# A change to a kernel

A Trainium2 kernel in raw Bass. Each change is traced through the code before it is run; then its result is given, and at the end why.

## The inputs

From the reference program:

~~~python
kernel_name = 'mk_xattn_ffn_d1_seqx_r8_46d9ff'
~~~

The reference program's inputs, by name, type and shape:

~~~text
x: float32 [64, 64, 128]
ctx_2048: float32 [64, 64, 256]
mask_BxS2_fk1: float32 [64, 64]
L0_xattn_W_src: float32 [256, 256]
L0_xattn_b_src: float32 [256]
L0_xattn_W_tgt: float32 [128, 128]
L0_xattn_b_tgt: float32 [128]
L0_xattn_W_out: float32 [128, 256]
L0_xattn_b_out: float32 [128]
L0_ffn_w_gate: float32 [352, 128]
L0_ffn_w_up: float32 [352, 128]
L0_ffn_w_down: float32 [128, 352]
~~~

## The kernel

This version passes the check below. Parts that the changes do not touch are left out, as marked.

~~~python
from contextlib import ExitStack
import concourse.bass as bass
from concourse import mybir
F32 = mybir.dt.float32
BF16 = mybir.dt.bfloat16
ALU = mybir.AluOpType
ACT = mybir.ActivationFunctionType
AX = mybir.AxisListType
P = 128
B, S, D = 64, 64, 128
C = 256
I = 352
H, HD = 8, 16
BLK = 16
TILES = 4
GT = TILES * P
NG = B * S // GT
PAIRS = H // 2
IP = 384
# ... lines 20 to 32 stand in the diff
    for k in range(2):
        step(k // 2, k % 2)
    with eng.Fori(1, NG // 2) as h:
        for par in range(2):
            step(h, par)
    for k in range(NG, NG + 2):
        step(k // 2, k % 2)
def run_lagged(eng, step, after_first=None):
    step(0, 0)
    if after_first:
        after_first()
    for k in range(1, 3):
        step(k // 2, k % 2)
    with eng.Fori(1, NG // 2 - 1) as h:
        step(h, 1)
        step(h + 1, 0)
    for k in range(NG - 1, NG + 3):
# ... lines 50 to 56 stand in the diff
        def bank(name):
            return ctx.enter_context(nc.psum_tensor(name, [P, 512], F32))
        def sem(name):
            return ctx.enter_context(nc.semaphore(name))
        def sems(name, n=2):
            return [sem(f"{name}{i}") for i in range(n)]
        ident = sb("ident", [P, P])
        sel = sb("sel", [2, 2, S], BF16)
        minus_half = sb("minus_half", [P, TILES])
# ... lines 66 to 75 stand in the diff
        xq_all = sb("xq_all", [P, NG * TILES, D])
        cT = [sb(f"cT{s}", [P, 2, GT]) for s in range(2)]
        mask_bc = [sb(f"mask_bc{s}", [P, GT]) for s in range(2)]
        mask_b = [sb(f"mask_b{s}", [2, TILES, S]) for s in range(2)]
        neg_mask = [sb(f"neg_mask{s}", [2, TILES, S], BF16) for s in range(2)]
        st1, mv1 = sb("st1", [P, TILES, 6]), sb("mv1", [P, TILES, 2])
        ve1, rs1 = sb("ve1", [P, TILES]), sb("rs1", [P, TILES])
        xn = sb("xn", [P, TILES, D])
        xnT = [sb(f"xnT{s}", [P, GT]) for s in range(2)]
        q_m = [sb(f"q_m{s}", [P, GT]) for s in range(2)]
        kf = [sb(f"kf{s}", [P, GT]) for s in range(2)]
        k_bd = [sb(f"k_bd{s}", [P, H, GT]) for s in range(2)]
        val = [sb(f"val{s}", [P, TILES, 2, PAIRS, 2 * HD]) for s in range(2)]
        mx = [sb(f"mx{i}", [P, H]) for i in range(2)]
        neg_mx = [sb(f"neg_mx{i}", [P, H]) for i in range(2)]
        prob = [sb(f"prob{j}", [P, H * S]) for j in range(TILES)]
        den = [sb(f"den{i}", [P, H]) for i in range(2)]
        rden = [sb(f"rden{i}", [P, H]) for i in range(2)]
        probT = [sb(f"probT{i}", [P, PAIRS, P]) for i in range(2)]
        updT = sb("updT", [P, GT])
# ... lines 96 to 108 stand in the diff
        ah = [sb(f"ah{i}", [P, I]) for i in range(2)]
        uh = [sb(f"uh{i}", [P, I]) for i in range(2)]
        rh = [sb(f"rh{i}", [P, I]) for i in range(2)]
# ... lines 112 to 119 stand in the diff
        g_bank, u_bank, ht_bank, t_bank, d_bank = banks[0:2], banks[2:4], banks[4:6], banks[6], banks[7]
        held = {n: sem(f"held_{n}") for n in ("sp", "pool", "dve")}
# ... lines 122 to 128 stand in the diff
            sem(n) for n in ("stat1", "aggr1", "var1", "rstd1", "xn_ok", "xb_ok", "nm_ok"))
# ... lines 130 to 141 stand in the diff
        out_tiles = out.rearrange("(n p) d -> p n d", p=P)
        cT_halves = ctxT.rearrange("(c p) t -> p c t", p=P)
        mask_tiles = mask.rearrange("(n b) s -> b n s", b=2)
        def tiles(g, n=TILES, j=0):
# ... lines 146 to 148 left out
        def _(sp):
            def load(h, par):
                g, s = h * 2 + par, par
                if past(g - 1):
                    sp.wait_ge(xn_ok, g - 1)
                    sp.sem_inc(held["sp"], 1)
                sp.dma_start(x_all[:, tiles(g), :], x_tiles[:, tiles(g), :]).then_inc(ld_x[s], 16)
                if past(g - 1):
                    sp.wait_ge(pe_v, g - 1)
                    sp.sem_inc(held["sp"], 1)
                if past(g - 1):
                    sp.wait_ge(pe_k, g - 1)
                    sp.sem_inc(held["sp"], 1)
                sp.dma_start(cT[s][:, :, :], cT_halves[:, :, bass.ds(g * GT, GT)]).then_inc(ld_c[s], 16)
                if past(g - 1):
                    sp.wait_ge(qm_ok, g - 1)
                    sp.sem_inc(held["sp"], 1)
                if past(g - 1):
                    sp.wait_ge(nm_ok, g - 1)
                    sp.sem_inc(held["sp"], 1)
                sp.dma_start(mask_bc[s][:, :],
                             mask_rows[:, bass.ds(g * GT, GT)].to_broadcast([P, GT])).then_inc(ld_m[s], 16)
                sp.dma_start(mask_b[s][:, :, :], mask_tiles[:, tiles(g), :]).then_inc(ld_m[s], 16)
            def spread_k(h, par):
                g, s = h * 2 + par, par
                sp.wait_ge(kf_ok, g + 1)
                sp.sem_inc(held["sp"], 1)
# ... lines 176 to 181 stand in the diff
                sp.dma_start(dst, src).then_inc(s, 16)
# ... lines 183 to 200 stand in the diff
                    if not isinstance(g1, int) or g1 + 1 < NG:
                        load_next(h, par)
                    spread_k(h, par)
            def load_next(h, par):
                load(h + par, 1 - par)
            for k in range(2):
                attn_step(0, k)
            with sp.Fori(1, NG // 2 - 1) as h:
                for par in range(2):
                    attn_step(h, par)
            for k in range(NG - 2, NG):
                attn_step(k // 2, k % 2)
            def xq_load(h, par):
                g, s = h * 2 + par, par
                sp.wait_ge(xq_ok, g + 2)
                sp.sem_inc(held["sp"], 1)
                if past(g - 1):
                    sp.wait_ge(pe_T, g - 1)
                    sp.sem_inc(held["sp"], 1)
                sp.dma_start(xqs[s][:, :, :], xq_all[:, tiles(g), :]).then_inc(ld_q[s], 16)
            def store(h, par):
                g, s = h * 2 + par, par
                sp.wait_ge(yo_ok, g + 1)
                sp.sem_inc(held["sp"], 1)
                sp.dma_start(out_tiles[:, tiles(g), :], y_out[s][:, :, :]).then_inc(out_d[s], 16)
            for k in range(4):
                xq_load(k // 2, k % 2)
            with sp.Fori(2, NG // 2) as h:
# ... lines 229 to 231 left out
            for k in range(NG - 4, NG):
                store(k // 2, k % 2)
            for s in range(2):
                sp.wait_ge(out_d[s], 16 * (NG // 2) + 16)
        @block.gpsimd
        def _(pool):
            pool.sem_inc(y2_ok, 1)
            pool.sem_inc(xq_ok, 1)
            nc.gpsimd.memset(ident[:, :], 0.0).then_inc(c_zero, 1)
            nc.gpsimd.memset(sel[:, :, :], 0.0).then_inc(c_zero, 1)
            nc.gpsimd.memset(minus_half[:, :], -0.5).then_inc(c_zero, 1)
            pool.wait_ge(c_zero, 3)
            nc.gpsimd.affine_select(out=ident[:, :], in_=ident[:, :], compare_op=ALU.not_equal, fill=1.0,
# ... lines 245 to 259 stand in the diff
            def mask_rows_of(h, par):
                g, s = h * 2 + par, par
                pool.wait_ge(ld_m[s], (h + 1) * 32)
                if past((g - 1) * TILES):
                    pool.wait_ge(pe_sb, (g - 1) * TILES)
                pool.sem_inc(held["pool"], 1)
                nc.gpsimd.tensor_scalar(neg_mask[s][:, :, :], mask_b[s][:, :, :], BIG, -BIG,
                                        ALU.mult, ALU.add).then_inc(nm_ok, 1)
            def y_of(g):
                pool.wait_ge(iv2_ok, g + 1)
                if past(g):
                    pool.wait_ge(r2_ok, g + 1)
                nc.gpsimd.tensor_tensor(y2[:, :, :], xn2[:, :, :],
                                        iv2[:, :].unsqueeze(2).to_broadcast([P, TILES * NB_X, BLK]),
                                        ALU.mult).then_inc(y2_ok, 1)
            def xq_of(g):
                pool.wait_ge(r2_ok, g + 2)
                nc.gpsimd.tensor_tensor(xq_all[:, tiles(g), :].rearrange("p t (n k) -> p (t n) k", k=BLK),
                                        r2[:, :, :],
                                        sc2[:, :].unsqueeze(2).to_broadcast([P, TILES * NB_X, BLK]),
                                        ALU.mult).then_inc(xq_ok, 1)
            def normalise_probs(n, j):
                pool.wait_ge(rd_ok, n + 1)
                p3 = prob[j][:, :].rearrange("p (h s) -> p h s", h=H)
                nc.gpsimd.tensor_tensor(p3, p3, rden[j % 2][:, :].unsqueeze(2).to_broadcast([P, H, S]),
                                        ALU.mult).then_inc(pn_ok, 1)
            def attn_step(h, par):
                g1 = h * 2 + par
                g2, g4 = g1 - 1, g1 - 3
                for j in range(TILES):
                    if lagged(g2, g2 * TILES + j - 1):
                        normalise_probs(g2 * TILES + j - 1, (j - 1) % TILES)
                    if j == 0 and on(g4):
                        rstd(var2, ve2, rstd2, rs2, g4)
                    if j == 1 and on(g1 + 1):
                        rstd(var1, ve1, rstd1, rs1, g1 + 1)
                    if j == 1 and on(g1):
                        mask_rows_of(h, par)
                    if j == 2 and on(g4):
                        y_of(g4)
                    if j == 3 and on(g1 + 1):
# ... lines 301 to 309 stand in the diff
                    pool.wait_ge(rh_ok, n - 1)
                nc.gpsimd.tensor_tensor(yh[i][:, :].rearrange("p (n k) -> p n k", k=BLK),
                                        hh[i][:, :].rearrange("p (n k) -> p n k", k=BLK),
                                        ivh[i][:, :].unsqueeze(2).to_broadcast([P, NB_H, BLK]),
                                        ALU.mult).then_inc(yh_ok, 1)
            def hq_tile(n, j):
# ... lines 316 to 319 left out
                nc.gpsimd.tensor_tensor(hq[i][:, 0:I].rearrange("p (n k) -> p n k", k=BLK),
                                        rh[i][:, :].rearrange("p (n k) -> p n k", k=BLK),
                                        sch[j][:, :].unsqueeze(2).to_broadcast([P, NB_H, BLK]),
                                        ALU.mult).then_inc(hq_ok, 1)
# ... lines 324 to 333 left out
        def _(act):
            def xnT_evac(g, s):
                act.wait_ge(pe_xnT, g + 1)
                if past(g - 1):
# ... lines 338 to 347 stand in the diff
                    act.wait_ge(pe_av, (g - 1) * TILES)
                act.wait_ge(v_zero, 2)
                vp = w0[:, :].rearrange("r (t p e d) -> r t p e d", t=TILES, p=PAIRS, e=2)
                for b in range(2):
                    for e in range(2):
                        last = nc.scalar.copy(val[s][64 * e:64 * e + 64, :, b, :, HD * e:HD * (e + 1)],
                                              vp[64 * b:64 * b + 64, :, :, e, :])
                last.then_inc(v_sb, 1)
            def exp(n, j):
# ... lines 357 to 362 left out
                for hd in range(H):
                    last = nc.scalar.activation(prob[j][:, hd * S:(hd + 1) * S], sb_bank[i][:, hd * S:(hd + 1) * S],
                                                ACT.Exp, bias=neg_mx[i][:, hd:hd + 1], scale=float(HD) ** -0.5,
                                                accum_out=den[i][:, hd:hd + 1])
                last.then_inc(p_ok, 1)
            def updT_evac(g, s):
# ... lines 369 to 375 stand in the diff
                    act.wait_ge(pe_av, n - 1)
                nc.scalar.copy(probT[i][:, :, :].rearrange("p a t -> p (a t)"), pt_bank[i][:, :]).then_inc(pT_sb, 1)
            def y2_abs(g):
                act.wait_ge(y2_ok, g + 2)
# ... lines 380 to 386 stand in the diff
                for j in range(TILES):
                    if lagged(g2, g2 * TILES + j - 2):
                        probT_evac(g2 * TILES + j - 2, j % 2)
                    if on(g1) and j == 0:
                        xnT_evac(g1, par)
# ... lines 392 to 394 left out
                        exp(g2 * TILES + j, j)
                    if on(g1) and j == 0:
                        k_evac(g1, h, par)
                    if on(g1) and j == 2:
# ... lines 399 to 409 stand in the diff
                    act.wait_ge(pe_gu, (g - 1) * TILES)
                nc.scalar.copy(xqT[s][:, :], t_bank[:, :]).then_inc(xqT_sb, 1)
            def silu(n, i):
                act.wait_ge(pe_gu, n + 1)
                if past(n - 1):
                    act.wait_ge(h_ok, n - 1)
                nc.scalar.activation(sg[i][:, :], g_bank[i][:, 0:I], ACT.Silu).then_inc(sg_ok, 1)
            def h_abs(n, i):
                act.wait_ge(yh_ok, n + 1)
                if past(n - 1):
                    act.wait_ge(rh_ok, n - 1)
                nc.scalar.activation(ah[i][:, :], yh[i][:, :], ACT.Abs, scale=MAGIC).then_inc(ah_ok, 1)
            def hT_evac(n, i):
# ... lines 423 to 425 left out
                nc.scalar.copy(hT[i][:, :, :].rearrange("p c t -> p (c t)"), ht_bank[i][:, 0:IP]).then_inc(hT_sb, 1)
# ... lines 427 to 441 left out
            with act.Fori(1, NG // 2 - 1) as h:
                for par in range(2):
                    ffn_step(h, par)
            for k in range(NG - 2, NG + 1):
                ffn_step(k // 2, k % 2)
        @block.vector
# ... lines 448 to 455 stand in the diff
                    last = nc.vector.bn_stats(st[:, j, :], x_all[:, tiles(g, 1, j), :].rearrange("p a d -> p (a d)"))
                last.then_inc(ok, 1)
            def aggregate(g, st, mv, ve, st_ok, ag_ok, ok):
                dve.wait_ge(st_ok, g + 1)
                dve.sem_inc(held["dve"], 1)
                for j in range(TILES):
                    last = nc.vector.bn_aggr(mv[:, j, :], st[:, j, :])
                last.then_inc(ag_ok, 1)
                dve.wait_ge(ag_ok, g + 1)
                nc.vector.tensor_scalar(ve[:, :], mv[:, :, 1], EPS, None, ALU.add).then_inc(ok, 1)
            def normalise(g, mv, rs, rs_ok, dst, ok):
                dve.wait_ge(rs_ok, g + 1)
                for j in range(TILES):
                    last = nc.vector.tensor_scalar(dst(j), x_all[:, tiles(g, 1, j), :].rearrange("p a d -> p (a d)"),
                                                   mv[:, j, 0:1], rs[:, j:j + 1], ALU.subtract, ALU.mult)
                last.then_inc(ok, 1)
# ... lines 472 to 478 left out
                    dve.wait_ge(pe_xnT, g)
                normalise(g, mv1, rs1, rstd1, lambda j: xn[:, j, :], xn_ok)
            def q_masked(g, h, s):
                dve.wait_ge(pe_q, g + 1)
# ... lines 483 to 489 stand in the diff
                dve.wait_ge(xb_ok, g + 1)
                xs = x_all[:, tiles(g), :]
                nc.vector.tensor_tensor(xs, w0[:, :].rearrange("p (t d) -> p t d", t=TILES), xs, ALU.add).then_inc(x1_ok, 1)
            def x2_add(g):
                dve.wait_ge(pe_ou, g + 2)
                dve.wait_ge(x1_ok, g + 1)
                xs = x_all[:, tiles(g), :]
                nc.vector.tensor_tensor(xs, w1[:, :].rearrange("p (t d) -> p t d", t=TILES), xs, ALU.add).then_inc(x2_ok, 1)
            def row_max(n, i):
                dve.wait_ge(pe_sb, n + 1)
                nc.vector.tensor_reduce(mx[i][:, :], sb_bank[i][:, :].rearrange("p (h s) -> p h s", h=H),
                                        AX.X, ALU.max).then_inc(mx_ok, 1)
# ... lines 502 to 504 left out
                nc.vector.tensor_scalar(neg_mx[i][:, :], mx[i][:, :], -float(HD) ** -0.5, None, ALU.mult).then_inc(nmx_ok, 1)
            def row_sum(n, i):
# ... lines 507 to 509 left out
                nc.vector.reciprocal(rden[i][:, :], den[i][:, :]).then_inc(rd_ok, 1)
            def s3_scale(g):
                if past(g):
                    dve.wait_ge(y2_ok, g + 1)
                normalise(g, mv2, rs2, rstd2,
                          lambda j: xn2[:, j * NB_X:(j + 1) * NB_X, :].rearrange("p n k -> p (n k)"), xn2_ok)
                dve.wait_ge(xn2_ok, g + 1)
                nc.vector.tensor_reduce(am2[:, :], xn2[:, :, :], AX.X, ALU.max,
                                        apply_absolute_value=True).then_inc(am2_ok, 1)
# ... lines 519 to 529 stand in the diff
                    dve.wait_ge(r2_ok, g + 1)
                nc.vector.scalar_tensor_tensor(out=u2[:, :, :], in0=a2[:, :, :], scalar=FLOOR * MAGIC, in1=y2[:, :, :],
                                               op0=ALU.max, op1=ALU.add).then_inc(u2_ok, 1)
                dve.wait_ge(u2_ok, g + 1)
                if past(g):
# ... lines 535 to 565 stand in the diff
                for j in range(TILES):
                    n = g2 * TILES + j
                    if on(g2):
                        row_max(n, j % 2)
                    if lagged(g2, n - 1):
                        row_sum(n - 1, (j - 1) % 2)
                    if j == 0 and on(g1 + 1):
                        s0_stats(h + par, 1 - par)
                    if j == 1 and on(g1):
                        q_masked(g1, h, par)
                    if j == 1 and on(g4):
                        s3_scale(g4)
                    if j == 2 and on(g1 + 1):
                        s0_apply(g1 + 1)
                    if j == 3 and on(g4):
                        s3_round(g4)
                    if j == 3 and on(g1):
                        x1_add(g1)
                    if j == 3 and on(g3):
                        x2_add(g3)
                        s3_stats(g3)
            def s3_stats(g):
# ... lines 588 to 595 stand in the diff
                    dve.wait_ge(yh_ok, n - 1)
                nc.vector.tensor_tensor(hh[i][:, :], u_bank[i][:, 0:I], sg[i][:, :], ALU.mult).then_inc(h_ok, 1)
            def h_max(n, i):
                dve.wait_ge(h_ok, n + 1)
                nc.vector.tensor_reduce(amh[:, :], hh[i][:, :].rearrange("p (n k) -> p n k", k=BLK), AX.X, ALU.max,
                                        apply_absolute_value=True).then_inc(amh_ok, 1)
            def h_scales(n, j):
                i = j % 2
# ... lines 604 to 615 stand in the diff
                    dve.wait_ge(rh_ok, n - 1)
                nc.vector.scalar_tensor_tensor(out=uh[i][:, :], in0=ah[i][:, :], scalar=FLOOR * MAGIC, in1=yh[i][:, :],
                                               op0=ALU.max, op1=ALU.add).then_inc(uh_ok, 1)
            def h_round_down(n, i):
# ... lines 620 to 622 left out
                nc.vector.scalar_tensor_tensor(out=rh[i][:, :], in0=ah[i][:, :], scalar=FLOOR * MAGIC, in1=uh[i][:, :],
                                               op0=ALU.max, op1=ALU.subtract).then_inc(rh_ok, 1)
            def residual(h, par):
                g, s = h * 2 + par, par
                dve.wait_ge(pe_dn, (g + 1) * TILES)
                if not isinstance(h, int) or h > 0:
                    dve.wait_ge(out_d[s], h * 16 + 16)
                nc.vector.tensor_tensor(y_out[s][:, :, :], d_bank[:, :].rearrange("p (t d) -> p t d", t=TILES),
                                        x_all[:, tiles(g), :], ALU.add).then_inc(yo_ok, 1)
# ... lines 632 to 649 left out
        def _(pe):
            def xn_transpose(g):
                pe.wait_ge(xn_ok, g + 1)
                if past(g):
                    pe.wait_ge(x1_ok, g)
                for j in range(TILES):
# ... lines 656 to 661 stand in the diff
                for c in range(2):
                    last = nc.tensor.matmul(w1[:, :], wsT[:, c, 0:D], cT[s][:, c, :], start=(c == 0), stop=(c == 1))
                last.then_inc(pe_k, 1)
            def q_project(g, s):
                pe.wait_ge(xnT_sb, g + 1)
                nc.tensor.matmul(w0[:, :], wtT[:, :], xnT[s][:, :], start=True, stop=True).then_inc(pe_q, 1)
            def v_project(g, s):
                pe.wait_ge(qm_ok, g + 1)
                for j in range(TILES):
                    for c in range(2):
                        last = nc.tensor.matmul(w0[:, j * P:(j + 1) * P], cT[s][:, c, j * P:(j + 1) * P],
                                                wsT[:, c, D:2 * D], start=(c == 0), stop=(c == 1))
                last.then_inc(pe_v, 1)
            def out_x(g, s):
                pe.wait_ge(v_sb, g + 1)
                for j in range(TILES):
                    last = nc.tensor.matmul(w0[:, j * P:(j + 1) * P], xnT[s][:, j * P:(j + 1) * P], woT[:, 0, :],
                                            start=True, stop=True)
                last.then_inc(pe_ox, 1)
            def scores(g, h, j, s):
                n, i = g * TILES + j, j % 2
                if j == 0:
                    pe.wait_ge(qm_ok, g + 1)
                    pe.wait_ge(mv_k[s], 16 * H * h)
# ... lines 686 to 688 left out
                nc.tensor.matmul(sb_bank[i][:, :], sel[:, :, :].rearrange("r b s -> r (b s)"),
                                 neg_mask[s][:, j:j + 1, :].to_broadcast([2, H, S]), start=True, stop=False,
                                 skip_group_check=True)
                for b in range(2):
                    t = slice(j * P + b * S, j * P + (b + 1) * S)
                    last = nc.tensor.matmul(sb_bank[i][64 * b:64 * b + 64, :], q_m[s][:, t], k_bd[s][:, :, t],
                                            start=False, stop=True, skip_group_check=True)
                last.then_inc(pe_sb, 1)
            def prob_transpose(n, j):
# ... lines 698 to 701 left out
                for p in range(PAIRS):
                    last = nc.tensor.transpose(pt_bank[i][:, p * P:(p + 1) * P], prob[j][:, p * P:(p + 1) * P], ident[:, :])
                last.then_inc(pe_pt, 1)
            def attend(n, g, j, s):
                pe.wait_ge(pT_sb, n + 1)
                pe.wait_ge(v_sb, g + 1)
                if j == 0 and past(g - 1):
                    pe.wait_ge(updT_sb, g - 1)
                for b in range(2):
                    for p in range(PAIRS):
                        last = nc.tensor.matmul(av_bank[s][32 * p:32 * p + 32, j * P + b * S:j * P + (b + 1) * S],
# ... lines 713 to 718 stand in the diff
                    pe.wait_ge(kf_ok, g + 3)
                if past(g):
                    pe.wait_ge(x2_ok, g + 1)
                for j in range(TILES):
                    last = nc.tensor.matmul(w1[:, j * P:(j + 1) * P], updT[:, j * P:(j + 1) * P], woT[:, 1, :],
                                            start=True, stop=True)
# ... lines 725 to 731 stand in the diff
                h2 = h + par
                for j in range(TILES):
                    n = g2 * TILES + j
                    gl, jl, sl = (g2, j - 2, 1 - par) if j >= 2 else (g3, j + 2, par)
# ... lines 736 to 739 left out
                    if on(g1):
                        if j == 0:
                            xn_transpose(g1)
                            k_project(g1, h, par)
                        if j == 1:
                            q_project(g1, par)
                        if j == 2:
                            v_project(g1, par)
                    if on(g1) and j == 3:
# ... lines 749 to 770 stand in the diff
                    pe.wait_ge(xqT_sb, g)
                for j in range(TILES):
                    last = nc.tensor.transpose(t_bank[:, j * P:(j + 1) * P], xqs[s][:, j, :], ident[:, :])
                last.then_inc(pe_T, 1)
            def gate_up(g, j, s):
                n, i = g * TILES + j, j % 2
                if j == 0:
                    pe.wait_ge(xqT_sb, g + 1)
                if past(n - 1):
                    pe.wait_ge(h_ok, n - 1)
                for c, b in enumerate((g_bank[i], u_bank[i])):
                    last = nc.tensor.matmul(b[:, 0:I], xqT[s][:, j * P:(j + 1) * P], guT[:, c, :],
                                            start=True, stop=True)
                last.then_inc(pe_gu, 1)
            def h_transpose(n, i):
# ... lines 786 to 788 left out
                for c in range(3):
                    last = nc.tensor.transpose(ht_bank[i][:, c * P:(c + 1) * P], hq[i][:, c * P:(c + 1) * P], ident[:, :])
                last.then_inc(pe_hT, 1)
            def down(n, g, j):
# ... lines 793 to 796 left out
                for c in range(3):
                    last = nc.tensor.matmul(d_bank[:, j * P:(j + 1) * P], hT[j % 2][:, c, :], wdT[:, c, :],
                                            start=(c == 0), stop=(c == 2))
                last.then_inc(pe_dn, 1)
            xq_transpose(0, 0, 0)
            pe.wait_ge(w_sb, 3)
# ... lines 803 to 816 left out
            with pe.Fori(1, NG // 2 - 1) as h:
                for par in range(2):
                    ffn_step(h, par)
            for k in range(NG - 2, NG + 1):
                ffn_step(k // 2, k % 2)
def lagged(g, n):
    return not isinstance(g, int) or 0 <= n < NG * TILES
def kernel(x, ctx_2048, mask_BxS2_fk1, L0_xattn_W_src, L0_xattn_b_src, L0_xattn_W_tgt, L0_xattn_b_tgt,
           L0_xattn_W_out, L0_xattn_b_out, L0_ffn_w_gate, L0_ffn_w_up, L0_ffn_w_down):
    import numpy as np
# ... lines 827 to 833 stand in the diff
        "ctxT": lay(np.asarray(ctx_2048).reshape(B * S, C).T),
# ... lines 835 to 843 stand in the diff
        "wu": lay(np.asarray(L0_ffn_w_up)),
        "wd": lay(np.asarray(L0_ffn_w_down)),
    }
    nc = bacc.Bacc("TRN2", target_bir_lowering=False, num_devices=1)
    args = [nc.dram_tensor(f"in_{n}", a.shape, mybir.dt.from_np(a.dtype), kind="ExternalInput").ap()
            for n, a in arrays.items()]
    out = nc.dram_tensor("out_y", (B * S, D), F32, kind="ExternalOutput").ap()
    xattn_ffn(nc, *args, out)
    r = run_bass_kernel_spmd(nc, [{f"in_{n}": a for n, a in arrays.items()}], core_ids=[0])
    return r.results[0]["out_y"].reshape(B, S, D)
~~~

## The check

Each version is built for the chip and then run in the instruction-level simulator with its race detector on. The run must end, and the outputs must be finite and agree with the reference within bounds. A version can fail by a data race, a semaphore race, a deadlock, NaN or inf, wrong values, a read of memory that it has not written, or a refusal by the build. The simulator fills memory that was never written with NaN and refuses most reads of bytes that still belong to an earlier tile.

## Change 1, to the kernel above

~~~diff
--- before.py
+++ after.py
@@ -20,13 +20,14 @@
 NB_X, NB_H = D // BLK, I // BLK
 WP = 88
 WR = I // WP
+WBLK = 2 * WR * NB_X
+WALL = WBLK + IP // BLK
 EPS = 1e-5
-U32 = mybir.dt.uint32
-NO_SIGN = 0x7FFFFFFF
 BIG = 1e30
 FLOOR = 1.0 + 2.0 ** -20
 MAGIC = 2.0 ** 22
-DOWN = 1.0 - 2.0 ** -22
+SIXTH_UP = (1.0 + 2.0 ** -22) / 6.0
+TINY, TINY_UP = 1e-12, 1e-12 * (1.0 + 2.0 ** -22)
 def past(value):
     return not isinstance(value, int) or value > 0
 def run_steps(eng, step):
@@ -50,7 +51,7 @@
         step(k // 2, k % 2)
 def on(g):
     return not isinstance(g, int) or 0 <= g < NG
-def xattn_ffn(nc, x, ctxT, mask, mask_rows, WsT, bs, WtT, bt, WoT, bo, wg, wu, wd, out):
+def xattn_ffn(nc, x, ctxT, mask, mask_rows, WsT, bkvq, WtT, WoT, bo, wg, wu, wd, out):
     with ExitStack() as ctx:
         def sb(name, shape, dt=F32):
             return ctx.enter_context(nc.sbuf_tensor(name, shape, dt))
@@ -66,10 +67,10 @@
         wsT = sb("wsT", [P, 2, 2 * D])
         wtT = sb("wtT", [P, D])
         woT = sb("woT", [P, 2, D])
-        b_k, b_v, b_q = sb("b_k", [P, 1]), sb("b_v", [P, 1]), sb("b_q", [P, 1])
+        b_kvq = sb("b_kvq", [P, 3])
+        b_k, b_v, b_q = (b_kvq[:, i:i + 1] for i in range(3))
         b_out = sb("b_out", [P, 1, D])
-        w_rows = sb("w_rows", [WP, 2 * WR, D])
-        wd_rows = sb("wd_rows", [P, IP])
+        w_all = sb("w_all", [P, WALL, BLK])
         guT = sb("guT", [P, 2, I])
         wdT = sb("wdT", [P, 3, D])
         x_all = sb("x_all", [P, NG * TILES, D])
@@ -96,13 +97,13 @@
         st2, mv2 = sb("st2", [P, TILES, 6]), sb("mv2", [P, TILES, 2])
         ve2, rs2 = sb("ve2", [P, TILES]), sb("rs2", [P, TILES])
         xn2 = sb("xn2", [P, TILES * NB_X, BLK])
-        am2, sc2, rc2, iv2 = (sb(n, [P, TILES * NB_X]) for n in ("am2", "sc2", "rc2", "iv2"))
+        am2, sc2, up2, iv2 = (sb(n, [P, TILES * NB_X]) for n in ("am2", "sc2", "up2", "iv2"))
         y2, a2, u2, r2 = (sb(n, [P, TILES * NB_X, BLK]) for n in ("y2", "a2", "u2", "r2"))
         xqs = [sb(f"xqs{s}", [P, TILES, D]) for s in range(2)]
         xqT = [sb(f"xqT{s}", [P, GT]) for s in range(2)]
         sg = [sb(f"sg{i}", [P, I]) for i in range(2)]
         hh = [sb(f"hh{i}", [P, I]) for i in range(2)]
-        amh, rch = sb("amh", [P, NB_H]), sb("rch", [P, NB_H])
+        amh, uph = sb("amh", [P, NB_H]), sb("uph", [P, NB_H])
         sch = [sb(f"sch{j}", [P, NB_H]) for j in range(TILES)]
         ivh = [sb(f"ivh{i}", [P, NB_H]) for i in range(2)]
         yh = [sb(f"yh{i}", [P, I]) for i in range(2)]
@@ -112,8 +113,9 @@
         hq = [sb(f"hq{i}", [P, IP]) for i in range(2)]
         hT = [sb(f"hT{i}", [P, 3, P]) for i in range(2)]
         y_out = [sb(f"y_out{s}", [P, TILES, D]) for s in range(2)]
-        wq_a, wq_y, wq_m = (sb(n, [P, 2 * WR * D]) for n in ("wq_a", "wq_y", "wq_m"))
-        wq_sc, wq_rc = sb("wq_sc", [P, 2 * WR * NB_X]), sb("wq_rc", [P, 2 * WR * NB_X])
+        wq_am, wq_nsc, wq_up, wq_iv = (sb(n, [P, WALL]) for n in ("wq_am", "wq_nsc", "wq_up", "wq_iv"))
+        wq_y, wq_a, wq_u, wq_r = (sb(n, [P, WALL, BLK]) for n in ("wq_y", "wq_a", "wq_u", "wq_r"))
+        warm = sb("warm", [P, TILES])
         banks = [bank(f"bank{i}") for i in range(8)]
         sb_bank, pt_bank, av_bank = banks[0:2], banks[2:4], banks[4:6]
         w0, w1 = banks[6], banks[7]
@@ -122,7 +124,9 @@
         ld_w, ld_fw, ld_x, ld_c, ld_m = sem("ld_w"), sem("ld_fw"), sems("ld_x"), sems("ld_c"), sems("ld_m")
         mv_k, ld_q, out_d = sems("mv_k"), sems("ld_q"), sems("out_d")
         c_zero, c_id, k_zero, v_zero = (sem(n) for n in ("c_zero", "c_id", "k_zero", "v_zero"))
-        fw_zero, w_step, w_t, w_sb = (sem(n) for n in ("fw_zero", "w_step", "w_t", "w_sb"))
+        fw_zero, w_zero, w_t, w_sb = (sem(n) for n in ("fw_zero", "w_zero", "w_t", "w_sb"))
+        wam_ok, wup_ok, wiv_ok, wy_ok, wa_ok, wu_ok, wr_ok, wq_ok = (
+            sem(n) for n in ("wam_ok", "wup_ok", "wiv_ok", "wy_ok", "wa_ok", "wu_ok", "wr_ok", "wq_ok"))
         pe_xnT, pe_k, pe_q, pe_v, pe_ox = (sem(n) for n in ("pe_xnT", "pe_k", "pe_q", "pe_v", "pe_ox"))
         pe_sb, pe_pt, pe_av, pe_ou = (sem(n) for n in ("pe_sb", "pe_pt", "pe_av", "pe_ou"))
         stat1, aggr1, var1, rstd1, xn_ok, xb_ok, nm_ok = (
@@ -130,12 +134,12 @@
         xnT_sb, kf_ok, qm_ok, v_sb, x1_ok = (sem(n) for n in ("xnT_sb", "kf_ok", "qm_ok", "v_sb", "x1_ok"))
         mx_ok, nmx_ok, p_ok, rd_ok, pn_ok, pT_sb, updT_sb, x2_ok = (
             sem(n) for n in ("mx_ok", "nmx_ok", "p_ok", "rd_ok", "pn_ok", "pT_sb", "updT_sb", "x2_ok"))
-        stat2, aggr2, var2, rstd2, xn2_ok, am2_ok, sc2_ok, rc2_ok, iv2_ok, y2_ok, a2_ok, u2_ok, r2_ok, xq_ok = (
-            sem(n) for n in ("stat2", "aggr2", "var2", "rstd2", "xn2_ok", "am2_ok", "sc2_ok", "rc2_ok",
+        stat2, aggr2, var2, rstd2, xn2_ok, am2_ok, sc2_ok, up2_ok, iv2_ok, y2_ok, a2_ok, u2_ok, r2_ok, xq_ok = (
+            sem(n) for n in ("stat2", "aggr2", "var2", "rstd2", "xn2_ok", "am2_ok", "sc2_ok", "up2_ok",
                              "iv2_ok", "y2_ok", "a2_ok", "u2_ok", "r2_ok", "xq_ok"))
         pe_T, pe_gu, pe_hT, pe_dn = (sem(n) for n in ("pe_T", "pe_gu", "pe_hT", "pe_dn"))
-        xqT_sb, sg_ok, h_ok, amh_ok, sch_ok, rch_ok, ivh_ok, yh_ok = (
-            sem(n) for n in ("xqT_sb", "sg_ok", "h_ok", "amh_ok", "sch_ok", "rch_ok", "ivh_ok", "yh_ok"))
+        xqT_sb, sg_ok, h_ok, amh_ok, sch_ok, uph_ok, ivh_ok, yh_ok = (
+            sem(n) for n in ("xqT_sb", "sg_ok", "h_ok", "amh_ok", "sch_ok", "uph_ok", "ivh_ok", "yh_ok"))
         ah_ok, uh_ok, rh_ok, hq_ok, hT_sb, yo_ok = (
             sem(n) for n in ("ah_ok", "uh_ok", "rh_ok", "hq_ok", "hT_sb", "yo_ok"))
         x_tiles = x.rearrange("(n p) d -> p n d", p=P)
@@ -176,6 +180,8 @@
                 if past((g - 1) * TILES):
                     sp.wait_ge(pe_sb, (g - 1) * TILES)
                     sp.sem_inc(held["sp"], 1)
+                if isinstance(g, int) and g < 2:
+                    sp.wait_ge(k_zero, 3)
                 for i in range(H):
                     sp.dma_start(k_bd[s][HD * i:HD * (i + 1), i, :], kf[s][HD * i:HD * (i + 1), :]).then_inc(mv_k[s], 16)
             def ld(dst, src, s):
@@ -183,18 +189,8 @@
             for s in range(2):
                 sp.sem_inc(out_d[s], 16)
             load(0, 0)
-            ld(wsT[:, :, :], WsT.rearrange("(c p) o -> p c o", p=P), ld_w)
-            ld(wtT[:, :], WtT, ld_w)
-            ld(b_k[:, :], bs[0:D, :], ld_w)
-            ld(b_v[:, :], bs[D:2 * D, :], ld_w)
-            ld(b_q[:, :], bt, ld_w)
             ld(woT[:, :, :], WoT.rearrange("(c p) o -> p c o", p=P), ld_w)
             ld(b_out[:, 0, :], bo.to_broadcast([P, D]), ld_w)
-            ld(w_rows[:, 0:WR, :], wg.rearrange("(r p) k -> p r k", p=WP), ld_fw)
-            ld(w_rows[:, WR:2 * WR, :], wu.rearrange("(r p) k -> p r k", p=WP), ld_fw)
-            ld(wd_rows[:, 0:I], wd, ld_fw)
-            sp.wait_ge(k_zero, 2)
-            sp.sem_inc(held["sp"], 1)
             def attn_step(h, par):
                 g1 = h * 2 + par
                 if on(g1):
@@ -245,15 +241,15 @@
                                     base=0, pattern=[[-1, P]], channel_multiplier=1).then_inc(c_id, 1)
             nc.gpsimd.affine_select(out=sel[:, :, :], in_=sel[:, :, :], compare_op=ALU.not_equal, fill=1.0,
                                     base=0, pattern=[[-1, 2], [0, S]], channel_multiplier=1).then_inc(c_id, 1)
-            for s in range(2):
-                nc.gpsimd.memset(val[s][:, :, :, :, :], 0.0).then_inc(v_zero, 1)
-            for i in range(2):
-                nc.gpsimd.memset(hq[i][:, I:IP], 0.0).then_inc(fw_zero, 1)
+            nc.gpsimd.memset(w_all[64:P, 0:WBLK, :], 0.0).then_inc(w_zero, 1)
+            pool.wait_ge(w_zero, 1)
+            nc.gpsimd.memset(w_all[:, WBLK + NB_H:WALL, :], 0.0).then_inc(w_zero, 1)
+            pool.wait_ge(w_zero, 2)
             def rstd(var_sem, var, ok, res, g):
                 pool.wait_ge(var_sem, g + 1)
                 nc.gpsimd.tensor_tensor(res[:, :], var[:, :], minus_half[:, :], ALU.pow).then_inc(ok, 1)
             def add_bias(g):
-                pool.wait_ge(ld_w, 16 * 7)
+                pool.wait_ge(ld_w, 16 * 5)
                 pool.wait_ge(xn_ok, g + 1)
                 xs = x_all[:, tiles(g), :]
                 nc.gpsimd.tensor_tensor(xs, xs, b_out[:, :, :].to_broadcast([P, TILES, D]), ALU.add).then_inc(xb_ok, 1)
@@ -301,9 +297,24 @@
                         add_bias(g1 + 1)
                     if j == 3 and on(g4):
                         xq_of(g4)
+            def weights_y():
+                pool.wait_ge(wiv_ok, 1)
+                nc.gpsimd.tensor_tensor(wq_y[:, :, :], w_all[:, :, :],
+                                        wq_iv[:, :].unsqueeze(2).to_broadcast([P, WALL, BLK]), ALU.mult).then_inc(wy_ok, 1)
+            def weights_scaled():
+                pool.wait_ge(wr_ok, 1)
+                nc.gpsimd.tensor_tensor(w_all[:, :, :], wq_r[:, :, :],
+                                        wq_nsc[:, :].unsqueeze(2).to_broadcast([P, WALL, BLK]), ALU.mult).then_inc(wq_ok, 1)
             rstd(var1, ve1, rstd1, rs1, 0)
+            nc.gpsimd.memset(k_bd[0][:, H // 2:H, :], 0.0).then_inc(k_zero, 1)
+            for s in range(2):
+                nc.gpsimd.memset(val[s][:, :, :, :, :], 0.0).then_inc(v_zero, 1)
+            weights_y()
             add_bias(0)
-            run_lagged(pool, attn_step)
+            nc.gpsimd.memset(k_bd[1][:, :, :], 0.0).then_inc(k_zero, 1)
+            for i in range(2):
+                nc.gpsimd.memset(hq[i][:, I:IP], 0.0).then_inc(fw_zero, 1)
+            run_lagged(pool, attn_step, weights_scaled)
             def y_tile(n, i):
                 pool.wait_ge(ivh_ok, n + 1)
                 if past(n - 1):
@@ -338,10 +349,11 @@
                     act.wait_ge(pe_ox, g - 1)
                 nc.scalar.copy(xnT[s][:, :], w0[:, :]).then_inc(xnT_sb, 1)
             def k_evac(g, h, s):
+                act.wait_ge(ld_w, 16 * 5)
                 act.wait_ge(pe_k, g + 1)
                 if past(h):
                     act.wait_ge(mv_k[s], 16 * H * h)
-                nc.scalar.activation(kf[s][:, :], w1[:, :], ACT.Identity, bias=b_k[:, 0:1]).then_inc(kf_ok, 1)
+                nc.scalar.activation(kf[s][:, :], w1[:, :], ACT.Identity, bias=b_k).then_inc(kf_ok, 1)
             def v_evac(g, s):
                 act.wait_ge(pe_v, g + 1)
                 if past((g - 1) * TILES):
@@ -369,7 +381,7 @@
                 act.wait_ge(pe_av, (g + 1) * TILES)
                 if past(g):
                     act.wait_ge(pe_ou, g + 1)
-                nc.scalar.activation(updT[:, :], av_bank[s][:, :], ACT.Identity, bias=b_v[:, 0:1]).then_inc(updT_sb, 1)
+                nc.scalar.activation(updT[:, :], av_bank[s][:, :], ACT.Identity, bias=b_v).then_inc(updT_sb, 1)
             def probT_evac(n, i):
                 act.wait_ge(pe_pt, n + 1)
                 if past(n - 1):
@@ -380,7 +392,25 @@
                 if past(g):
                     act.wait_ge(r2_ok, g + 1)
                 nc.scalar.activation(a2[:, :, :], y2[:, :, :], ACT.Abs, scale=MAGIC).then_inc(a2_ok, 1)
-            act.wait_ge(ld_w, 16 * 7)
+            def weights_abs():
+                act.wait_ge(wy_ok, 1)
+                nc.scalar.activation(wq_a[:, :, :], wq_y[:, :, :], ACT.Abs, scale=MAGIC).then_inc(wa_ok, 1)
+            def weight_evac(c):
+                act.wait_ge(w_t, c + 1)
+                if c < 2:
+                    nc.scalar.copy(guT[:, c, :], w0[:, 0:I]).then_inc(w_sb, 1)
+                else:
+                    nc.scalar.copy(wdT[:, :, :].rearrange("p c n -> p (c n)"), w0[:, 0:IP]).then_inc(w_sb, 1)
+            act.dma_start(wsT[:, :, :], WsT.rearrange("(c p) o -> p c o", p=P)).then_inc(ld_w, 16)
+            act.dma_start(b_kvq[:, :], bkvq.rearrange("(c p) o -> p (c o)", p=P)).then_inc(ld_w, 16)
+            act.dma_start(wtT[:, :], WtT).then_inc(ld_w, 16)
+            act.wait_ge(w_zero, 2)
+            for r, w in ((0, wg), (1, wu)):
+                act.dma_start(w_all[0:WP, r * WBLK // 2:(r + 1) * WBLK // 2, :].rearrange("p (r n) k -> p r (n k)", r=WR),
+                              w.rearrange("(r p) k -> p r k", p=WP)).then_inc(ld_fw, 16)
+            act.dma_start(w_all[:, WBLK:WBLK + NB_H, :].rearrange("p n k -> p (n k)"), wd).then_inc(ld_fw, 16)
+            act.wait_ge(c_zero, 3)
+            nc.scalar.activation(warm[:, :], minus_half[:, :], ACT.Exp)
             def attn_step(h, par):
                 g1 = h * 2 + par
                 g2, g3, g4 = g1 - 1, g1 - 2, g1 - 3
@@ -399,11 +429,9 @@
                         v_evac(g1, par)
                     if on(g4) and j == 2:
                         y2_abs(g4)
-            run_lagged(act, attn_step)
-            act.wait_ge(w_t, 3)
-            nc.scalar.copy(guT[:, 0, :], g_bank[0][:, 0:I]).then_inc(w_sb, 1)
-            nc.scalar.copy(guT[:, 1, :], u_bank[0][:, 0:I]).then_inc(w_sb, 1)
-            nc.scalar.copy(wdT[:, :, :].rearrange("p c n -> p (c n)"), ht_bank[0][:, 0:IP]).then_inc(w_sb, 1)
+                    if isinstance(g1, int) and g1 == NG and j < 3:
+                        weight_evac(j)
+            run_lagged(act, attn_step, weights_abs)
             def xqT_evac(g, s):
                 act.wait_ge(pe_T, g + 1)
                 if past((g - 1) * TILES):
@@ -448,8 +476,7 @@
         def _(dve):
             dve.sem_inc(x2_ok, 1)
             dve.sem_inc(r2_ok, 1)
-            for s in range(2):
-                nc.vector.memset(k_bd[s][:, :, :], 0.0).then_inc(k_zero, 1)
+            nc.vector.memset(k_bd[0][:, 0:H // 2, :], 0.0).then_inc(k_zero, 1)
             def stats(g, st, ok):
                 dve.sem_inc(held["dve"], 1)
                 for j in range(TILES):
@@ -483,7 +510,7 @@
                 dve.wait_ge(ld_m[s], (h + 1) * 32)
                 if past((g - 1) * TILES):
                     dve.wait_ge(pe_sb, (g - 1) * TILES)
-                nc.vector.scalar_tensor_tensor(out=q_m[s][:, :], in0=w0[:, :], scalar=b_q[:, 0:1],
+                nc.vector.scalar_tensor_tensor(out=q_m[s][:, :], in0=w0[:, :], scalar=b_q,
                                                in1=mask_bc[s][:, :], op0=ALU.add, op1=ALU.mult).then_inc(qm_ok, 1)
             def x1_add(g):
                 dve.wait_ge(pe_ox, g + 1)
@@ -519,11 +546,10 @@
                 dve.wait_ge(am2_ok, g + 1)
                 if past(g):
                     dve.wait_ge(xq_ok, g + 1)
-                nc.vector.tensor_scalar(sc2[:, :], am2[:, :], -1.0 / 6.0, -1e-12, ALU.mult, ALU.min).then_inc(sc2_ok, 1)
-                dve.wait_ge(sc2_ok, g + 1)
-                nc.vector.reciprocal(rc2[:, :], sc2[:, :]).then_inc(rc2_ok, 1)
-                dve.wait_ge(rc2_ok, g + 1)
-                nc.vector.tensor_scalar(iv2[:, :], rc2[:, :], -DOWN, None, ALU.mult).then_inc(iv2_ok, 1)
+                nc.vector.tensor_scalar(up2[:, :], am2[:, :], SIXTH_UP, TINY_UP, ALU.mult, ALU.max).then_inc(up2_ok, 1)
+                nc.vector.tensor_scalar(sc2[:, :], am2[:, :], -1.0 / 6.0, -TINY, ALU.mult, ALU.min).then_inc(sc2_ok, 1)
+                dve.wait_ge(up2_ok, g + 1)
+                nc.vector.reciprocal(iv2[:, :], up2[:, :]).then_inc(iv2_ok, 1)
             def s3_round(g):
                 dve.wait_ge(a2_ok, g + 1)
                 if past(g):
@@ -535,31 +561,26 @@
                     dve.wait_ge(xq_ok, g + 1)
                 nc.vector.scalar_tensor_tensor(out=r2[:, :, :], in0=a2[:, :, :], scalar=FLOOR * MAGIC, in1=u2[:, :, :],
                                                op0=ALU.max, op1=ALU.subtract).then_inc(r2_ok, 1)
-            steps = [0]
-            def link(ins):
-                steps[0] += 1
-                ins.then_inc(w_step, 1)
-                dve.wait_ge(w_step, steps[0])
-            def quantise(w, rows, nb):
-                a, y, m = (t[0:rows, 0:nb * BLK].rearrange("p (n k) -> p n k", k=BLK) for t in (wq_a, wq_y, wq_m))
-                sc, rc = wq_sc[0:rows, 0:nb], wq_rc[0:rows, 0:nb]
-                per_block = lambda t: t.unsqueeze(2).to_broadcast([rows, nb, BLK])
-                link(nc.vector.tensor_reduce(sc, w, AX.X, ALU.max, apply_absolute_value=True))
-                link(nc.vector.tensor_scalar(sc, sc, 1.0 / 6.0, 1e-12, ALU.mult, ALU.max))
-                link(nc.vector.reciprocal(rc, sc))
-                link(nc.vector.tensor_scalar(rc, rc, DOWN, None, ALU.mult))
-                link(nc.vector.tensor_tensor(y, w, per_block(rc), ALU.mult))
-                link(nc.vector.tensor_scalar(m.bitcast(U32), y.bitcast(U32), NO_SIGN, None, ALU.bitwise_and))
-                link(nc.vector.tensor_scalar(m, m, FLOOR, MAGIC, ALU.max, ALU.mult))
-                link(nc.vector.tensor_tensor(a, y, m, ALU.add))
-                link(nc.vector.tensor_tensor(a, a, m, ALU.subtract))
-                link(nc.vector.tensor_tensor(w, a, per_block(sc), ALU.mult))
-            def quantise_weights():
+            def weights_scales():
                 dve.wait_ge(ld_fw, 16 * 3)
-                quantise(w_rows[:, :, :].rearrange("p r (n k) -> p (r n) k", k=BLK), WP, 2 * WR * NB_X)
-                quantise(wd_rows[:, 0:I].rearrange("p (n k) -> p n k", k=BLK), P, NB_H)
+                dve.wait_ge(w_zero, 2)
+                nc.vector.tensor_reduce(wq_am[:, :], w_all[:, :, :], AX.X, ALU.max,
+                                        apply_absolute_value=True).then_inc(wam_ok, 1)
+                dve.wait_ge(wam_ok, 1)
+                nc.vector.tensor_scalar(wq_up[:, :], wq_am[:, :], SIXTH_UP, TINY_UP, ALU.mult, ALU.max).then_inc(wup_ok, 1)
+                nc.vector.tensor_scalar(wq_nsc[:, :], wq_am[:, :], -1.0 / 6.0, -TINY, ALU.mult, ALU.min)
+                dve.wait_ge(wup_ok, 1)
+                nc.vector.reciprocal(wq_iv[:, :], wq_up[:, :]).then_inc(wiv_ok, 1)
+            def weights_round():
+                dve.wait_ge(wa_ok, 1)
+                nc.vector.scalar_tensor_tensor(out=wq_u[:, :, :], in0=wq_a[:, :, :], scalar=FLOOR * MAGIC,
+                                               in1=wq_y[:, :, :], op0=ALU.max, op1=ALU.add).then_inc(wu_ok, 1)
+                dve.wait_ge(wu_ok, 1)
+                nc.vector.scalar_tensor_tensor(out=wq_r[:, :, :], in0=wq_a[:, :, :], scalar=FLOOR * MAGIC,
+                                               in1=wq_u[:, :, :], op0=ALU.max, op1=ALU.subtract).then_inc(wr_ok, 1)
             s0_stats(0, 0)
             s0_apply(0)
+            weights_scales()
             def attn_step(h, par):
                 g1 = h * 2 + par
                 g2, g3, g4 = g1 - 1, g1 - 2, g1 - 3
@@ -588,8 +609,7 @@
                 dve.wait_ge(x2_ok, g + 2)
                 stats(g, st2, stat2)
                 aggregate(g, st2, mv2, ve2, stat2, aggr2, var2)
-            nc.vector.memset(wd_rows[:, I:IP], 0.0).then_inc(fw_zero, 1)
-            run_lagged(dve, attn_step, quantise_weights)
+            run_lagged(dve, attn_step, weights_round)
             def h_product(n, i):
                 dve.wait_ge(sg_ok, n + 1)
                 if past(n - 1):
@@ -604,12 +624,11 @@
                 dve.wait_ge(amh_ok, n + 1)
                 if past(n - 3):
                     dve.wait_ge(hq_ok, n - 3)
-                nc.vector.tensor_scalar(sch[j][:, :], amh[:, :], -1.0 / 6.0, -1e-12,
+                nc.vector.tensor_scalar(uph[:, :], amh[:, :], SIXTH_UP, TINY_UP, ALU.mult, ALU.max).then_inc(uph_ok, 1)
+                nc.vector.tensor_scalar(sch[j][:, :], amh[:, :], -1.0 / 6.0, -TINY,
                                         ALU.mult, ALU.min).then_inc(sch_ok, 1)
-                dve.wait_ge(sch_ok, n + 1)
-                nc.vector.reciprocal(rch[:, :], sch[j][:, :]).then_inc(rch_ok, 1)
-                dve.wait_ge(rch_ok, n + 1)
-                nc.vector.tensor_scalar(ivh[i][:, :], rch[:, :], -DOWN, None, ALU.mult).then_inc(ivh_ok, 1)
+                dve.wait_ge(uph_ok, n + 1)
+                nc.vector.reciprocal(ivh[i][:, :], uph[:, :]).then_inc(ivh_ok, 1)
             def h_round_up(n, i):
                 dve.wait_ge(ah_ok, n + 1)
                 if past(n - 1):
@@ -656,6 +675,7 @@
                     last = nc.tensor.transpose(w0[:, j * P:(j + 1) * P], xn[:, j, :], ident[:, :])
                 last.then_inc(pe_xnT, 1)
             def k_project(g, h, s):
+                pe.wait_ge(ld_w, 16 * 5)
                 pe.wait_ge(ld_c[s], (h + 1) * 16)
                 if past(g - 2):
                     pe.wait_ge(x2_ok, g - 2 + 1)
@@ -713,6 +733,23 @@
                                                 val[s][:, j, b, p, :], probT[j % 2][:, p, b * S:(b + 1) * S],
                                                 start=True, stop=True)
                 last.then_inc(pe_av, 1)
+            def weight_transpose(c):
+                if c == 0:
+                    pe.wait_ge(wq_ok, 1)
+                    pe.wait_ge(x1_ok, NG)
+                else:
+                    pe.wait_ge(w_sb, c)
+                if c < 2:
+                    for r in range(WR):
+                        b = (c * WR + r) * NB_X
+                        last = nc.tensor.transpose(w0[:, r * WP:(r + 1) * WP], w_all[0:WP, b:b + NB_X, :].rearrange(
+                            "p n k -> p (n k)"), ident[0:WP, 0:WP])
+                else:
+                    for r in range(IP // P):
+                        b = WBLK + r * NB_X
+                        last = nc.tensor.transpose(w0[:, r * P:(r + 1) * P], w_all[:, b:b + NB_X, :].rearrange(
+                            "p n k -> p (n k)"), ident[:, :])
+                last.then_inc(w_t, 1)
             def out_upd(g):
                 pe.wait_ge(updT_sb, g + 1)
                 if on(g + 2):
@@ -725,7 +762,6 @@
                 last.then_inc(pe_ou, 1)
             pe.sem_inc(pe_ou, 1)
             pe.wait_ge(c_id, 2)
-            pe.wait_ge(ld_w, 16 * 7)
             def attn_step(h, par):
                 g1 = h * 2 + par
                 g2, g3 = g1 - 1, g1 - 2
@@ -749,22 +785,16 @@
                         out_x(g1, par)
                     if on(g3) and j == 3:
                         out_upd(g3)
+                    if isinstance(g1, int) and g1 == NG and j < 3:
+                        weight_transpose(j)
                     if lagged(g2, n - 2):
                         attend(n - 2, gl, jl, sl)
             run_steps(pe, attn_step)
-            pe.wait_ge(w_step, 20)
-            pe.wait_ge(fw_zero, 3)
+            pe.wait_ge(fw_zero, 2)
             pe.wait_ge(p_ok, NG * TILES)
             pe.wait_ge(pT_sb, NG * TILES)
             pe.wait_ge(updT_sb, NG)
             pe.wait_ge(x2_ok, NG + 1)
-            for gate, b in ((0, g_bank[0]), (1, u_bank[0])):
-                for r in range(WR):
-                    last = nc.tensor.transpose(b[:, r * WP:(r + 1) * WP], w_rows[:, gate * WR + r, :], ident[0:WP, 0:WP])
-                last.then_inc(w_t, 1)
-            for c in range(3):
-                last = nc.tensor.transpose(ht_bank[0][:, c * P:(c + 1) * P], wd_rows[:, c * P:(c + 1) * P], ident[:, :])
-            last.then_inc(w_t, 1)
             def xq_transpose(g, h, s):
                 pe.wait_ge(ld_q[s], (h + 1) * 16)
                 if past(g):
@@ -827,7 +857,7 @@
     import concourse.bacc as bacc
     from concourse.bass_utils import run_bass_kernel_spmd
     lay = np.ascontiguousarray
-    ws, b_src = np.asarray(L0_xattn_W_src).T, np.asarray(L0_xattn_b_src)
+    ws = np.asarray(L0_xattn_W_src).T
     mask = np.asarray(mask_BxS2_fk1)
     arrays = {
         "x": lay(np.asarray(x).reshape(B * S, D)),
@@ -835,9 +865,8 @@
         "mask": lay(mask),
         "mask_rows": lay(mask.reshape(1, B * S)),
         "WsT": lay(ws),
-        "bs": lay(b_src.reshape(2 * D, 1)),
+        "bkvq": lay(np.concatenate([np.asarray(L0_xattn_b_src), np.asarray(L0_xattn_b_tgt)]).reshape(3 * D, 1)),
         "WtT": lay(np.asarray(L0_xattn_W_tgt).T),
-        "bt": lay(np.asarray(L0_xattn_b_tgt).reshape(D, 1)),
         "WoT": lay(np.asarray(L0_xattn_W_out).T),
         "bo": lay(np.asarray(L0_xattn_b_out).reshape(1, D)),
         "wg": lay(np.asarray(L0_ffn_w_gate)),
~~~

### Trace

1. Hunks in order.
- Constants: `WBLK`, `WALL`, `SIXTH_UP`, `TINY`, `TINY_UP`; `U32`, `NO_SIGN` and `DOWN` go.
- Inputs and buffers: `b_kvq` replaces three biases; `w_all` replaces `w_rows` and `wd_rows`; `up2`, `uph` and the new `wq_*` tiles and `warm` arrive.
- Semaphores: `w_zero`, `wam_ok` to `wq_ok`, `up2_ok`, `uph_ok`; `w_step`, `rc2_ok`, `rch_ok` go.
- SP: a `k_zero` wait of 3 in `spread_k`; most weight loads leave.
- Pool: `w_all` pads, moved memsets of `val`, `hq`, `k_bd`, and `weights_y` and `weights_scaled`.
- ACT: six DMAs, `warm`, `weights_abs`, `weight_evac` at `g1 == NG`.
- DVE: half of one `k_bd` memset, new scale arithmetic, `weights_scales`, `weights_round`.
- PE: `ld_w` wait moves to `k_project`; `weight_transpose` uses `w0` inside attention; the old tail transposes go.
- Host: `bkvq` is concatenated.

2. Sizes. `WR` = 352/88 = 4, `NB_X` = 8, `WBLK` = 64, `WALL` = 64 + 24 = 88. The gate DMA fills blocks 0:32, the up DMA 32:64, both on partitions 0:88. The `wd` DMA fills blocks 64:86 on all partitions, 22*16 = 352 columns. The memsets fill partitions 64:128 of blocks 0:64 and blocks 86:88 everywhere. Is any byte of `w_all` unwritten when the full-width reduce reads it? Partitions 88:128 of blocks 0:64 are zeroed, and the rest is loaded or zeroed. None is left.

3. Partitions 64:88 are both zeroed and loaded. Can the memset land on top of the weights? ACT issues the loads after `act.wait_ge(w_zero, 2)`, and both memsets carry increments. DVE then waits for `ld_fw` 48, which is the full total of three DMAs, so no partial count is used.

4. `ld_w`: ACT issues `wsT`, `b_kvq`, `wtT`; SP issues `woT`, `b_out`. That is 5*16 = 80, equal to every wait. Two queues feed it, but only the total is awaited. `q_masked` reads `b_q` without its own wait; `pe_q` follows `k_project` on PE, which waited for 80. `out_x` and `q_project` are likewise later on PE. `updT_evac` follows `k_evac` on ACT, which waits for 80.

5. Bias content: `(c p) o -> p (c o)` puts bias rows 0:128, 128:256, 256:384 in columns 0, 1, 2, hence k, v, q. This matches the concatenation. The last dimension steps 128 elements; the Trainium skill's DMA page says such a pattern lowers to one descriptor per element, which is slow rather than illegal. 384 descriptors over the engines is far below the limit. Merging `c` with an `o` of size 1 is representable with a single step.

6. SBUF. Removed: 4096 + 1536 + 12288 + 512 bytes, besides small biases. Added: 5*5632 + 4*352 + 16 = 29584. Summing all declared tiles gives about 203980 bytes per partition, of which `k_bd` is 32768 and `x_all` and `xq_all` 16384 each. The SBUF page gives about 208 KiB usable, 212992 bytes. About 9000 bytes remain.

7. `k_zero`: DVE increments once, Pool twice, total 3. SP waits for 3 at g = 0 and g = 1, the first uses of both slots. Does SP starve Pool? The last memset follows `weights_y` and `add_bias(0)`, needing `wiv_ok`, `ld_w` 80 and `xn_ok` 1. `load(0, 0)`, `woT` and `b_out` were issued earlier by SP, and the other loads by ACT. DVE reaches `weights_scales` after `s0_apply(0)`, which needs only Pool's earlier `rstd`. The chain advances.

8. Start-up cycle among engines. ACT step 0 needs `v_zero` 2, given before Pool blocks in `weights_y`. DVE step 0 at j=3 needs `xb_ok` 1, given by `add_bias(0)`. Pool step 0 needs `xn_ok` 2 from DVE at j=2. Then ACT `weights_abs` waits for `wy_ok` 1, already due; DVE `weights_round` waits for `wa_ok`; Pool `weights_scaled` waits for `wr_ok`. Each predecessor lies earlier in its own stream. No cycle.

9. `wq_nsc` is written with no increment. Can Pool read it stale? Pool waits for `wr_ok`, set by a DVE instruction two waits later. The PSUM page says the VectorE queue is strict FIFO and engine-attached updates fire on completion; the VectorE page says an unheld next op may start before the drain ends. Here the later `wiv_ok`, `wa_ok` and `wu_ok` waits lie between as well, with Pool and ACT work in the chain, so the write is complete.

10. Arithmetic: u = max(a, F*M) + y and r = max(a, F*M) - u = -round(y). `wq_nsc` is negative, so the two minus signs cancel in the product. A zero block gives `up` = 1e-12, `iv` near 1e12, y = 0 and r = 0, finite. `TINY_UP` and `SIXTH_UP` replace multiplying the reciprocal by `DOWN`; they shift it down by the same 2^-22.

11. `up2` is computed after `am2_ok` and read after `up2_ok`; `sc2` keeps its `xq_ok` guard. `iv2` reuse is guarded by `y2_ok` in `s3_scale`. For `ivh`, `h_product(n)` waits for `yh_ok` n-1, so tile n-2, the earlier user of that slot, has been read. `uph` has its reader and writer on DVE.

12. `weight_transpose` runs at PE step 8, where `NG` = 8. Other users of `w0` are gated by `on(g1)` and are absent. PE waits for `x1_ok` 8, meaning `x1_add(7)` has read the bank; that followed `out_x(7)`, which waited for `v_sb`. c=1 and c=2 wait for `w_sb` 1 and 2. Outputs are 4*88 = 352 and 3*128 = 384 columns, inside one bank.

13. Could PE j=1 wait for an ACT evacuation that waits for PE j=1? `weight_evac(0)` is in ACT j=0, after `exp(28)`, whose scores PE issued in j=0. `weight_evac(1)` in ACT j=1 needs only PE j=1 transposes and the scores of 29. `attend(27)`, at PE j=1, needs an evacuation placed earlier in ACT j=1. The exact position of `updT_evac` is left out, but no printed dependency closes a loop.

14. The FFN begins with `xq_transpose(0, 0, 0)` into `t_bank`, which is `w0`, before `pe.wait_ge(w_sb, 3)`. Can that overlap `weight_evac(2)` reading `w0`? PE first waits for `p_ok` 32. That increment is `exp(31)`, ACT step 8, j=3; `weight_evac(2)` is j=2 on the same FIFO engine. `pT_sb` 32 and `updT_sb` 8 come later still. The bank is free.

15. `hq` pads: `fw_zero` totals 2 and PE waits for 2. The `warm` activation reads `minus_half` after `c_zero` 3 and nothing reads `warm`.

16. No fault follows from the printed lines. The riskiest new access is the reuse of `w0` by `xq_transpose(0, 0, 0)` behind the last weight evacuation, closed by `pe.wait_ge(p_ok, NG * TILES)`. Remaining doubt lies in the strided bias load and the omitted lines. The forecast is a pass.

Verdict before the run: it passes the check (chance of passing: 85 in 100).

### Result

The version was refused by the build.

~~~text
ValueError: Your last dimension for in_bkvq ap.ap=[[1, 128], [128, 3]] isn't contiguous! This results in O(n) DMAs for 1 element each. Fix or silence with `dma_start(..., allow_slow_non_contiguous=True)` or `with nc.allow_non_contiguous_dma(reason=...)`, which add [1, 1] padding
  line 880, in kernel: xattn_ffn(nc, *args, out)
  line 344, in xattn_ffn: @block.scalar
  line 405, in _: act.dma_start(b_kvq[:, :], bkvq.rearrange("(c p) o -> p (c o)", p=P)).then_inc(ld_w, 16)
~~~

## Trying a fix

The build refuses the load of `b_kvq`. The message shows the source `in_bkvq` as `[[1, 128], [128, 3]]`: 128 partitions with step 1, then 3 elements with step 128. Change 1 makes the host array with `.reshape(3 * D, 1)`, so k, v and q lie in three runs of 128 values. `bkvq.rearrange("(c p) o -> p (c o)", p=P)` then takes one value from each run for a partition, and the innermost dimension is not contiguous. Step 5 computed this pattern but held it only slow. A repair can place the three biases of a partition side by side in DRAM. The host can store `[D, 3]` and keep one DMA, so the `ld_w` total of 80 stays; three DMAs would change every count, and silencing the message would leave the load slow. The other printed loads end in contiguous runs.

~~~diff
--- before.py
+++ after.py
@@ -403,5 +403,5 @@
                     nc.scalar.copy(wdT[:, :, :].rearrange("p c n -> p (c n)"), w0[:, 0:IP]).then_inc(w_sb, 1)
             act.dma_start(wsT[:, :, :], WsT.rearrange("(c p) o -> p c o", p=P)).then_inc(ld_w, 16)
-            act.dma_start(b_kvq[:, :], bkvq.rearrange("(c p) o -> p (c o)", p=P)).then_inc(ld_w, 16)
+            act.dma_start(b_kvq[:, :], bkvq).then_inc(ld_w, 16)
             act.dma_start(wtT[:, :], WtT).then_inc(ld_w, 16)
             act.wait_ge(w_zero, 2)
@@ -866,5 +866,5 @@
         "mask_rows": lay(mask.reshape(1, B * S)),
         "WsT": lay(ws),
-        "bkvq": lay(np.concatenate([np.asarray(L0_xattn_b_src), np.asarray(L0_xattn_b_tgt)]).reshape(3 * D, 1)),
+        "bkvq": lay(np.concatenate([np.asarray(L0_xattn_b_src), np.asarray(L0_xattn_b_tgt)]).reshape(3, D).T),
         "WtT": lay(np.asarray(L0_xattn_W_tgt).T),
         "WoT": lay(np.asarray(L0_xattn_W_out).T),
~~~

`reshape(3, D).T` made contiguous by `lay` gives `[128, 3]` with k, v, q in columns 0, 1, 2, so the DMA reads three adjacent values per partition. `b_k`, `b_v` and `b_q` keep their columns, and no tile size or semaphore count changes. The refusal came before any simulation, so a fault in the `w_all` path, the reuse of `w0` or an omitted line could still show. The traced orders make a pass likely. Chance of passing: 85 in 100.

The patched version failed with a data race.

~~~text
RaceCondition: Serialization hazard (Pool instruction with Q7 core 4 writing SBUF partitions 64-79 then Pool instruction with Q7 core 0 writing SBUF partitions 64-79): the earlier instruction is Pool instruction #9 and engine Pool is only synchronized with Pool instructions through #7 when the current instruction issues; two Q7 cores both reading, or both writing, the same 16 SBUF partitions at the same time can corrupt data and hang the Pool engine (seen on trn2 hardware). Make the Pool engine wait for the earlier instruction's completion before it issues the current one.
Earlier instruction:
I-354 :  PL TensorScalarAffineSelect out=[dt.float32@ident_set:[[128, 128], [1, 128]]] in=[R[Pool_val_1065353216_355], dt.float32@ident_set:[[128, 128], [1, 128]]] base=0 pattern=[[-1, 128]] channel_multiplier=1 compare_op=AluOpType.not_equal fill_value=nan  update:S[c_id]++1
Current instruction:
[cut]
~~~

### A second try, on top of the first

The first fault is gone, and a second one that it hid now shows. The message names Pool instruction #9, the `affine_select` on `ident`, whose core 4 writes partitions 64-79; Pool is synchronized only through #7. The current instruction is cut, but the next Pool write that starts at partition 64 is the `memset` of `w_all[64:P, 0:WBLK, :]`, added by change 1. Cores count from the start partition, so its core 0 writes 64-79. `pool.wait_ge(c_zero, 3)` covers only the three memsets; nothing waits for `c_id` on Pool there. A repair can wait for `ident` before that `memset`. `pool.wait_ge(c_id, 2)` counts both selects. The far side is already covered by `pool.wait_ge(w_zero, 1)`, and the other printed Pool operands start at partition 0.

~~~diff
--- before.py
+++ after.py
@@ -242,4 +242,5 @@
             nc.gpsimd.affine_select(out=sel[:, :, :], in_=sel[:, :, :], compare_op=ALU.not_equal, fill=1.0,
                                     base=0, pattern=[[-1, 2], [0, S]], channel_multiplier=1).then_inc(c_id, 1)
+            pool.wait_ge(c_id, 2)
             nc.gpsimd.memset(w_all[64:P, 0:WBLK, :], 0.0).then_inc(w_zero, 1)
             pool.wait_ge(w_zero, 1)
~~~

Both selects raise `c_id` on completion and need only `c_zero`, so the wait for 2 is met and core 4 has finished before core 0 starts on partitions 64-79. PE waits for the same count, which stays 2, and no deadlock arises. The run stopped early, so the weight path, the `k_bd` split and the `w0` reuse are still unproven by simulation. The traced orders hold, which favours a pass. Chance of passing: 84 in 100.

The patched version passed the check.

The run confirms both patches together: the first alone had met the race, the wait was not run without the first, and the patched version was not run on a chip. For the check, the patch cures the refusal, and the wait closes the race between Q7 cores. The wait also holds Pool for the select on `sel`, giving up that overlap. The `memset` could instead start at partition 0: ACT loads only after `act.wait_ge(w_zero, 2)`, and the cores would match. That alternative was not run.

## Why change 1 failed

The rule that decides the first fault is the builder's, known from its message: in raw Bass, as here, a `dma_start` whose last dimension steps over elements is refused unless slow access is explicitly allowed. Before the change, the loads of `b_k`, `b_v` and `b_q` each moved one element per partition, so no stride stood between elements.

The second fault has another rule. In a Pool compute instruction the Q7 cores are counted from the operand's start partition, so two instructions that start at different partitions can give the same 16 partitions to different cores. The Trainium skill's GPSIMD page says that consecutive Pool instructions are no barrier between those cores, and where the later one reads partitions that a different core wrote, it puts a wait on the earlier one's completion between them. Before the change, every printed Pool operand here started at partition 0, so each core kept its own partitions, and no such wait was needed for writes that share no bytes. The `memset` on `w_all[64:P, 0:WBLK, :]` broke that alignment. This hazard is real on trn2, but the refused build hid it.

On a chip. The build refuses this version, so no program exists and nothing reaches a chip.

The trace in hindsight. Step 5 reached the right line and went wrong there, with "slow rather than illegal". It took the skill page's account of the cost as a statement that the builder accepts the pattern, and relied on the descriptor limit, which is a different rule. The printed code gave a reason to doubt: the passing kernel split the biases over three loads with one element per row, and its other rearranged loads, such as `wsT` with `"(c p) o -> p c o"`, keep a contiguous last dimension. Step 16 repeated the doubt but ranked `w0` as the riskiest access, and its "No fault follows from the printed lines" is false for both faults.

The trace missed the second fault. Step 3 asked only whether the `memset` could land on the weights; it never compared the `memset`'s start partition with that of the Pool instructions before it, although step 2 wrote out "64:128". The patched version adds the wait that this comparison calls for.

Step 9 miscounts: between the write of `wq_nsc` and the instruction that sets `wr_ok`, DVE has more than two waits, namely the one on `wup_ok`, those of its attention step 0, and those on `wa_ok` and `wu_ok`. The wait on `wiv_ok` is Pool's. The conclusion of step 9 stands. Step 5's bias order is right, and the patched version keeps it.

To carry over. When a change merges several loads into one `dma_start` through `rearrange`, write out the [step, count] pairs of the DRAM side: if the last pair has a count above 1 and a step above 1, with no allow flag, this builder refuses it in raw Bass. When a change adds a Pool instruction whose operand starts at another partition than those of the Pool instructions around it, recount which Q7 core serves each 16 partitions and wait for any unfinished neighbour that gives them to another core, where both instructions read them or both write them.
